# Perceiver layer: cross-attention over a long context, then gated expert layers

A Trainium2 kernel in raw Bass, and a series of changes to it. Each change is traced through the code, then its result is given.

The first stage projects the context chunk by chunk into keys, held as high and low parts, and values, all stored in DRAM, and forms the queries and the first head's early row maxima. The second stage runs one step per head: the tensor engine issues score pairs into PSUM banks 0 to 3, the scalar engine exponentiates them into `prob`, and the tensor engine accumulates value products in bank `OUT`, while GpSimd adds `prob` tiles into `pool_sum`. Between these, ring items in banks 5, 6 and 7 carry the next head's maxima, the previous head's final sum and the negated maximum; the vector engine takes each item, and `ring_at` computes the position and count that both sides wait for. Within a stage, all order between engines comes from explicit semaphores such as `st_ready`, `exp_done`, `pv_done`, `pool_added`, `ring_ready` and `ring_free`. A third stage applies the projections, the gate and the experts.

## The inputs

The reference program's inputs, by name, type and shape:

~~~text
x: float32 [1, 512, 512]
ctx_1024: float32 [1, 8192, 512]
L0_xattn_Wq: float32 [512, 512]
L0_xattn_bq: float32 [512]
L0_xattn_Wk: float32 [512, 512]
L0_xattn_bk: float32 [512]
L0_xattn_Wv: float32 [512, 512]
L0_xattn_bv: float32 [512]
L0_xattn_We: float32 [512, 512]
L0_xattn_be: float32 [512]
L0_attn_W_qkva: float32 [1536, 512]
L0_attn_gamma: float32 [512]
L0_ffn_gate_w: float32 [16, 512]
L0_ffn_w1: float32 [16, 512, 512]
L0_ffn_w2: float32 [16, 512, 512]
L0_ffn_shared_gu: float32 [1024, 512]
L0_ffn_shared_down: float32 [512, 512]
~~~

## The kernel

This version passes the check below. Parts that the changes do not touch are left out, as marked.

~~~python
from contextlib import ExitStack
import concourse.bass as bass
from concourse import mybir
F32 = mybir.dt.float32
F32R = mybir.dt.float32r
ALU = mybir.AluOpType
ACT = mybir.ActivationFunctionType
AX = mybir.AxisListType
P = 128
D = 512
KT = D // P
T = 512
TT = T // P
S = 8192
H = 16
E = D // H
HT = P // E
CH = 512
NCH = S // CH
KEYT = S // P
NG = KEYT // 4
QUARTERS = 4
QK = S // QUARTERS
NEXP = 16
TOPK = 4
LN_EPS = 1e-5
NORM_EPS = 1e-12
SCALE = float(E) ** -0.5
PASS1_GROUPS = 14
PASS1 = [("max", k // TT, k % TT) for k in range(NCH * TT)]
RING = (5, 6, 7)
ITEMS = len(PASS1) + 2
LATE_CHUNKS = (0, 1, NCH - 2, NCH - 1)
EARLY = (NCH - len(LATE_CHUNKS)) * TT
LATE = [(EARLY + n, ("max", LATE_CHUNKS[n // TT], n % TT)) for n in range(TT * len(LATE_CHUNKS))]
SUM = 2 * len(PASS1) // PASS1_GROUPS
SROWS = 3 * E + 2
PAIRS = KEYT // 2
SLOTS = 6
POOL_PAIRS = KEYT // 3
POOL_ADDS = POOL_PAIRS - 1
def slot_of(u, p):
    return (p + SLOTS // 2 * u) % SLOTS
def slot_before(u, p):
    for back in range(1, 2 * SLOTS):
# ... lines 46 to 48 left out
def pool_adds(p):
    return max([1] + [t // 3 for t in (2 * p, 2 * p + 1) if t % 3])
def number(n):
    return n + 1 if n >= SUM else n
def schedule(first, last):
    out = []
    n = len(PASS1)
    for g in range(NG):
        mine = [] if last else [("item", number(k)) + PASS1[k] for k in
                                range(min(n, g * n // PASS1_GROUPS), min(n, (g + 1) * n // PASS1_GROUPS))]
        cuts = [mine[0:1], mine[1:2], mine[2:3], mine[3:]]
        if g == 1 and not first:
            cuts[3] = cuts[3] + [("item", SUM, "sum", 0, 0)]
        if g == NG - 1 and not last:
            cuts[1] = cuts[1] + [("item", ITEMS - 1, "neg", 0, 0)]
        for b in range(2):
            out.append(("st", g, b))
            out += cuts[2 * b]
            if g > 0 or not first:
                out.append(("pv", (g - 1) % NG, b))
            out += cuts[2 * b + 1]
    return out
def ring_at(h, k):
    banks, bank = len(RING), k % len(RING)
    if isinstance(h, int) and h == H - 1:
        k = bank
    left_out = [number(n) for n in range(EARLY)] + [SUM, ITEMS + SUM]
    if isinstance(h, int) and h < 1:
        left_out = [n for n in left_out if n < (h + 1) * ITEMS + k]
    return ((h + 1) * ITEMS + k - len(left_out),
            (h + 1) * (ITEMS // banks) + k // banks - len([n for n in left_out if n % banks == bank]), bank)
def wait(eng, sem, value):
    if isinstance(value, int) and value <= 0:
        return
    eng.wait_ge(sem, value)
def perceiver_program(nc, x, ctxT, wq, bq, wk, bk, wv, bv, we, be, w_qkvaT, gamma, gate_wT, w1T, w2T,
                      sguT, sdownT, out):
    def rows(ap):
        return ap.rearrange("(k p) n -> p k n", p=P)
    kh_d = nc.dram_tensor("kh_scratch", (D, S), F32, kind="Internal").ap()
    kl_d = nc.dram_tensor("kl_scratch", (D, S), F32, kind="Internal").ap()
    qh_d = nc.dram_tensor("qh_scratch", (D, T), F32, kind="Internal").ap()
    ql_d = nc.dram_tensor("ql_scratch", (D, T), F32, kind="Internal").ap()
    v_d = nc.dram_tensor("v_scratch", (H, P, KEYT * E), F32, kind="Internal").ap()
    att_d = nc.dram_tensor("att_scratch", (D, T), F32, kind="Internal").ap()
    den_d = nc.dram_tensor("den_scratch", (D, T), F32, kind="Internal").ap()
    with ExitStack() as whole:
        def alloc(ctx):
            return (lambda name, shape, dt=F32: ctx.enter_context(nc.sbuf_tensor(name, shape, dt)))
        def sem(name):
            return whole.enter_context(nc.semaphore(name))
        sb = alloc(whole)
        psum = whole.enter_context(nc.psum_tensor("psum", [P, 8, 512], F32))
        X = sb("X", [P, TT, D])
        XN = sb("XN", [P, TT, D])
        AH = sb("AH", [P, KT, T], F32R)
        AL = sb("AL", [P, KT, T], F32R)
# ... lines 106 to 143 left out
        adds = [0]
        def row_moments_dve(eng, add=None):
            for t in range(TT):
                if add is not None:
                    adds[0] += 1
                    add(t).then_inc(dve_added, 1)
                    eng.wait_ge(dve_added, adds[0])
                ins = eng.bn_stats(stats[:, t, :], X[:, t, :])
# ... lines 152 to 154 left out
            link(eng, ins)
        def layer_norm_dve(eng, add=None):
            row_moments_dve(eng, add)
            eng.tensor_scalar(ve[:, :], mv[:, :, 1], LN_EPS, None, ALU.add).then_inc(dve_ve, 1)
            inverse_root_dve(eng)
            for t in range(TT):
# ... lines 161 to 163 left out
        def preload(eng, func):
            eng.activation(warm[:, preloads[0]:preloads[0] + 1], ident[:, 0:1], func)
            preloads[0] += 1
# ... lines 167 to 187 left out
        with ExitStack() as ctx:
# ... lines 189 to 201 left out
            FIRST = 7
            VBANK = (4, 5, 6, 4)
            WQ, WK, WV = range(3)
            ORDER = (WK, WV, WQ)
# ... lines 206 to 231 left out
            def _(eng):
                def load_w(n, w):
                    eng.dma_start(wraw[:, n, :, :], rows(w)).then_inc(s_w[n], 16)
                load_w(WK, wk)
                eng.dma_start(craw[:, 0, :, :], rows(ctxT)[:, :, 0:CH]).then_inc(s_c[0], 16)
                eng.dma_start(bcol[:, 1, :], bk).then_inc(s_kv_bias, 16)
                eng.dma_start(brow[:, 0, :], bv.to_broadcast([P, D])).then_inc(s_kv_bias, 16)
                load_w(WV, wv)
                eng.dma_start(craw[:, 1, :, :], rows(ctxT)[:, :, CH:2 * CH]).then_inc(s_c[1], 16)
                eng.dma_start(X[:, :, :], x.rearrange("(k p) n -> p k n", p=P)).then_inc(s_x, 16)
                load_w(WQ, wq)
                eng.dma_start(bcol[:, 0, :], bq).then_inc(s_small, 16)
                eng.dma_start(bcol[:, 2, :], gamma).then_inc(s_small, 16)
                eng.dma_start(brow[:, 1, :], be.to_broadcast([P, D])).then_inc(s_small, 16)
                def load_chunks(i, late):
                    for u in range(2):
                        eng.wait_ge(dve_cl, i * 2 + u - 1)
                        eng.dma_start(craw[:, u, :, :], rows(ctxT)[:, :, bass.ds((i * 2 + u) * CH, CH)])\
                           .then_inc(s_c[u], 16)
                        if not late:
                            continue
                        eng.wait_ge(s_kvst, 48 * (i * 2 + u - 1))
                        for part, src in enumerate((kh_d, kh_d, kl_d)):
                            eng.dma_start(kfirst[part * E:(part + 1) * E, u, :].bitcast(F32),
                                          src[0:E, bass.ds((i * 2 + u - 2) * CH, CH)]).then_inc(s_kf[u], 16)
                load_chunks(1, False)
                with eng.Fori(2, NCH // 2) as i:
                    load_chunks(i, True)
            @block.gpsimd
            def _(eng):
                eng.memset(ident[:, :], 0.0).then_inc(s_ident, 1)
                eng.wait_ge(s_ident, 1)
                eng.affine_select(out=ident[:, :], in_=ident[:, :], compare_op=ALU.not_equal, fill=1.0, base=0,
                                  pattern=[[-1, P]], channel_multiplier=1).then_inc(s_ident, 1)
                for n, w in enumerate(ORDER):
                    eng.wait_ge(act_wh, n + 1)
                    eng.tensor_tensor(wl[:, w, :, :], wraw[:, w, :, :], wh[:, w, :, :].bitcast(F32), ALU.subtract)\
                       .then_inc(pool_wl, 1)
                eng.wait_ge(s_qst, 32)
                for part, src in enumerate((qh_d, ql_d, qh_d)):
                    eng.dma_start(qfirst[part * E:(part + 1) * E, :].bitcast(F32), src[0:E, :]).then_inc(s_qf, 16)
                eng.wait_ge(pool_wl, 3)
                eng.dma_start(wraw[:, WQ, :, :], rows(we)).then_inc(s_we, 16)
                eng.wait_ge(we_hi, 1)
                eng.tensor_tensor(AL[:, :, :], wraw[:, WQ, :, :], AH[:, :, :].bitcast(F32), ALU.subtract)\
                   .then_inc(we_lo, 1)
            @block.scalar
            def _(eng):
                def high_w(w):
                    eng.wait_ge(s_w[w], 16)
                    eng.activation(wh[:, w, :, :], wraw[:, w, :, :], ACT.Copy).then_inc(act_wh, 1)
                def split(i, u):
                    c = i * 2 + u
                    eng.wait_ge(s_c[u], 16 * i + 16)
                    wait(eng, pe_v, 4 * (c - 1))
                    eng.activation(chi[:, u, :, :], craw[:, u, :, :], ACT.Copy).then_inc(act_ch, 1)
                def chunk(i, u, last=False, queries=False):
                    c = i * 2 + u
                    if not last:
                        split(i + u, 1 - u)
                    wait(eng, s_kvst, 48 * c)
                    for m in range(KT):
                        eng.wait_ge(pe_k, 4 * c + m + 1)
                        eng.activation(khi[:, m, :], psum[:, m, :], ACT.Identity, bias=bcol[:, 1, m:m + 1])\
                           .then_inc(act_kh, 1)
                    if queries:
                        for k in range(KT):
                            eng.wait_ge(pe_tr, k + 1)
                            eng.activation(AH[:, k, :], psum[:, k, :], ACT.Copy).then_inc(act_hi, 1)
                    cols = bass.ds(c * CH, CH)
                    eng.wait_ge(act_kh, 4 * c + 4)
                    eng.dma_start(rows(kh_d)[:, :, cols], khi[:, :, :].bitcast(F32)).then_inc(s_kvst, 16)
                    eng.wait_ge(dve_kl, 4 * c + 4)
                    eng.dma_start(rows(kl_d)[:, :, cols], klo[:, :, :].bitcast(F32)).then_inc(s_kvst, 16)
                    eng.wait_ge(dve_v, 4 * c + 4)
                    eng.dma_start(v_d.rearrange("h p n -> p h n")[:, :, bass.ds(c * 4 * E, 4 * E)],
                                  vsb[:, :, :, :].rearrange("p h t e -> p h (t e)")).then_inc(s_kvst, 16)
                high_w(WK)
                split(0, 0)
                high_w(WV)
                eng.wait_ge(s_kv_bias, 16 * 2)
                chunk(0, 0)
                eng.wait_ge(s_ident, 2)
                root_act(eng, 1)
                high_w(WQ)
                chunk(0, 1, queries=True)
                for m in range(KT):
                    eng.wait_ge(pe_q, KT)
                    eng.wait_ge(dve_q, m + 1)
                    eng.activation(AH[:, m, :], q32[:, m, :], ACT.Copy).then_inc(act_qh, 1)
                eng.wait_ge(act_qh, KT)
                eng.dma_start(rows(qh_d), AH[:, :, :].bitcast(F32)).then_inc(s_qst, 16)
                eng.wait_ge(dve_ql, KT)
                eng.dma_start(rows(ql_d), AL[:, :, :].bitcast(F32)).then_inc(s_qst, 16)
                with eng.Fori(1, NCH // 2 - 1) as i:
                    chunk(i, 0)
                    chunk(i, 1)
                eng.wait_ge(s_we, 16)
                eng.wait_ge(s_qst, 32)
                eng.activation(AH[:, :, :], wraw[:, WQ, :, :], ACT.Copy).then_inc(we_hi, 1)
                chunk(NCH // 2 - 1, 0)
                chunk(NCH // 2 - 1, 1, last=True)
                eng.wait_ge(s_kvst, 48 * NCH)
            @block.tensor
            def _(eng):
                def keys(c, u):
                    for m in range(KT):
                        wait(eng, dve_kl, 4 * (c - 1) + m + 1)
                        product3(eng, psum[:, m, :], wh[:, WK, :, :], wl[:, WK, :, :], chi[:, u, :, :], clo[:, u, :, :],
                                 slice(m * P, (m + 1) * P)).then_inc(pe_k, 1)
                def values(i, u, first=True):
                    c = i * 2 + u
                    for t in range(4):
                        if first:
                            if t == 0:
                                eng.wait_ge(s_kf[u], 48 * (i - 1))
                            wait(eng, first_taken, 4 * (c - 4) + t)
                            eng.matmul(psum[:, FIRST, :], qfirst[:, t * P:(t + 1) * P], kfirst[:, u, :],
                                       start=True, stop=True).then_inc(first_ready, 1)
                        wait(eng, dve_v, 4 * c + 1 if t == 3 else 4 * (c - 1) + (t + 1 if t else 4))
                        product3(eng, psum[:, VBANK[t], :], chi[:, u, :, :], clo[:, u, :, :], wh[:, WV, :, :],
                                 wl[:, WV, :, :], slice(t * P, (t + 1) * P)).then_inc(pe_v, 1)
                def chunk(i, u, first=True):
                    c = i * 2 + u
                    eng.wait_ge(act_ch, c + 1)
# ... lines 357 to 392 left out
            def _(eng):
                def split(c, u):
                    eng.wait_ge(act_ch, c + 1)
                    eng.tensor_tensor(clo[:, u, :, :], craw[:, u, :, :], chi[:, u, :, :].bitcast(F32), ALU.subtract)\
                       .then_inc(dve_cl, 1)
                def chunk(i, u, last=False, queries=False, first=True):
                    c = i * 2 + u
                    if not last:
                        split(c + 1, 1 - u)
                    for m in range(KT):
                        eng.wait_ge(act_kh, 4 * c + m + 1)
                        eng.scalar_tensor_tensor(out=klo[:, m, :], in0=psum[:, m, :], scalar=bcol[:, 1, m:m + 1],
                                                 in1=khi[:, m, :].bitcast(F32), op0=ALU.add, op1=ALU.subtract)\
                           .then_inc(dve_kl, 1)
                    if queries:
                        for k in range(KT):
                            eng.wait_ge(act_hi, k + 1)
                            eng.tensor_tensor(AL[:, k, :], psum[:, k, :], AH[:, k, :].bitcast(F32), ALU.subtract)\
                               .then_inc(dve_lo, 1)
                    wait(eng, s_kvst, 48 * c)
                    for t in range(4):
                        if first:
                            eng.wait_ge(first_ready, 4 * (c - 4) + t + 1)
                            eng.tensor_reduce(mx[:, t, :][:, bass.ds(c - 2, 1)], psum[:, FIRST, :], AX.X, ALU.max)\
                               .then_inc(first_taken, 1)
                        eng.wait_ge(pe_v, 4 * c + t + 1)
                        eng.tensor_tensor(vsb[:, :, t, :], psum[:, VBANK[t], :].rearrange("p (h e) -> p h e", e=E),
                                          brow[:, 0, :].rearrange("p (h e) -> p h e", e=E), ALU.add)\
                           .then_inc(dve_v, 1)
                split(0, 0)
                eng.wait_ge(s_kv_bias, 16 * 2)
                chunk(0, 0, first=False)
                eng.wait_ge(s_x, 16)
                layer_norm_dve(eng)
                chunk(0, 1, queries=True, first=False)
                eng.wait_ge(s_small, 16 * 3)
                for m in range(KT):
                    eng.wait_ge(pe_q, m + 1)
                    eng.tensor_scalar(q32[:, m, :], psum[:, m, :], bcol[:, 0, m:m + 1], SCALE,
                                      ALU.add, ALU.mult).then_inc(dve_q, 1)
                for m in range(KT):
                    eng.wait_ge(act_qh, m + 1)
                    eng.tensor_tensor(AL[:, m, :], q32[:, m, :], AH[:, m, :].bitcast(F32), ALU.subtract)\
                       .then_inc(dve_ql, 1)
                chunk(1, 0, first=False)
                chunk(1, 1, first=False)
                with eng.Fori(2, NCH // 2 - 1) as i:
                    chunk(i, 0)
                    chunk(i, 1)
                chunk(NCH // 2 - 1, 0)
                chunk(NCH // 2 - 1, 1, last=True)
        with ExitStack() as ctx:
# ... lines 445 to 458 left out
            const_c = sem("const_c")
            s_kq = [[sem(f"s_k{n}q{q}") for q in range(QUARTERS)] for n in range(2)]
            s_q1 = [sem(f"s_q1_{n}") for n in range(2)]
            s_q2 = [sem(f"s_q2_{n}") for n in range(2)]
            s_vh = [sem(f"s_vh{n}") for n in range(2)]
            st_ready = sem("st_ready")
            exp_done = sem("exp_done")
            pv_done = sem("pv_done")
            pool_added = sem("pool_added")
            ring_ready = sem("ring_ready")
            ring_free = [sem(f"ring_free{n}") for n in range(len(RING))]
            nm_zero = sem("nm_zero")
            nm_ready = sem("nm_ready")
            max_step = sem("max_step")
            sums_out = sem("sums_out")
            last_sums = sem("last_sums")
            s_xt = sem("s_xt")
            inverted = sem("inverted")
            s_attst = [sem(f"s_attst{n}") for n in range(2)]
            def taken(eng, at):
                eng.wait_ge(ring_free[at[2]], at[1] + 1)
            OUT = 4
            block = ctx.enter_context(nc.Block())
            def head_rows(ap, h):
                return ap[bass.ds(h * E, E), :]
            @block.sync
            def _(eng):
                def load_quarter(h, n, q):
                    cols = slice(q * QK, (q + 1) * QK)
                    for part, src in enumerate((kh_d, kh_d, kl_d)):
                        eng.dma_start(ks[n][part * E:(part + 1) * E, cols].bitcast(F32), head_rows(src, h)[:, cols])\
                           .then_inc(s_kq[n][q], 16)
                def load_q(h, tile, s):
                    for part, src in enumerate((qh_d, ql_d, qh_d)):
                        eng.dma_start(tile[part * E:(part + 1) * E, :].bitcast(F32), head_rows(src, h))\
                           .then_inc(s, 16)
                def load_v(h, n):
                    eng.dma_start(vh[n][:, :, :].rearrange("p t e -> p (t e)"), v_d[h, :, :]).then_inc(s_vh[n], 16)
# ... lines 497 to 507 left out
                def store(h, u):
                    taken(eng, ring_at(h + 1, SUM))
                    eng.dma_start(head_rows(att_d, h), att[u][0:E, :]).then_inc(s_attst[u], 16)
                    eng.dma_start(head_rows(den_d, h), att[u][E:2 * E, :]).then_inc(s_attst[u], 16)
                def load_outputs(xt, xd, heads, part):
                    for n in range(2):
                        eng.wait_ge(s_attst[n], 16 + 32 * len(range(n, heads, 2)))
                    eng.dma_start(xt, part(att_d)).then_inc(s_xt, 16)
                    eng.dma_start(xd, part(den_d)).then_inc(s_xt, 16)
                def step(i, u, first=False, has_next=True, has_next2=True):
                    h = i * 2 + u
                    if has_next2:
                        eng.wait_ge(nm_ready, h + 1)
                        load_q(h + 2, qmax[u], s_q1[u])
                    if has_next:
                        wait(eng, pv_done, PAIRS * h)
                        load_q(h + 1, qexp[1 - u], s_q2[1 - u])
                        load_v(h + 1, 1 - u)
                    if not has_next:
                        load_outputs(XN[:, 0:KT - 1, :], xd[:, 0:KT - 1, :], (KT - 1) * HT, lambda ap: rows(ap)[:, 0:KT - 1, :])
                    if not first:
                        store(h - 1, 1 - u)
                    if not has_next:
                        done = (HT - 1) * E
                        load_outputs(XN[0:done, KT - 1, :], xd[0:done, KT - 1, :], H - 1, lambda ap: ap[D - P:D - P + done, :])
                    if has_next2:
                        for q in range(QUARTERS):
                            eng.wait_ge(st_ready, PAIRS * h + PAIRS // QUARTERS * (q + 1))
                            load_quarter(h + 2, u, q)
                step(0, 0, first=True)
# ... lines 538 to 544 left out
            def _(eng):
                eng.memset(ones[:, :], 1.0).then_inc(const_c, 1)
                eng.memset(sel[:, :], 0.0).then_inc(const_c, 1)
                for j in range(4):
                    half = sel[:, j // 3 * E:(j // 3 + 1) * E]
                    eng.wait_ge(const_c, 2 + j)
                    eng.affine_select(out=half, in_=half, compare_op=ALU.not_equal, fill=1.0,
                                      base=-E * j, pattern=[[-1, E]], channel_multiplier=1).then_inc(const_c, 1)
                for n in range(2):
                    eng.wait_ge(const_c, 6 + n)
                    eng.memset(ks[n][3 * E:SROWS, :].bitcast(F32), 1.0).then_inc(const_c, 1)
                eng.wait_ge(const_c, 8)
                def step(h, u, use_over=True):
                    for k in range(1, POOL_PAIRS):
                        if k == 1 and use_over:
                            taken(eng, ring_at(h - 1, SUM))
                        eng.wait_ge(exp_done, h * PAIRS + (3 * k + 2) // 2 + 1)
                        tiles = [(3 * n + 1 + SLOTS * u) % (2 * SLOTS) for n in (0, k)]
                        pair = prob[:, tiles[1]:tiles[1] + 2, :]
                        if k == 1:
                            so_far = prob[:, tiles[0]:tiles[0] + 2, :]
                        else:
                            so_far = pool_sum[u][:, :, :]
                            eng.wait_ge(pool_added, h * POOL_ADDS + k - 1)
                        eng.tensor_tensor(pool_sum[u][:, :, :], so_far, pair, ALU.add).then_inc(pool_added, 1)
                step(0, 0, use_over=False)
                step(1, 1, use_over=False)
                with eng.Fori(1, H // 2) as i:
                    step(i * 2, 0)
                    step(i * 2 + 1, 1)
            @block.scalar
            def _(eng):
                def copy_out(h):
                    eng.wait_ge(pv_done, PAIRS * (h + 1))
                    eng.activation(osb[:, :], psum[:, OUT, :], ACT.Copy).then_inc(sums_out, 1)
                def step(h, u, first=False):
                    for p in range(PAIRS):
                        eng.wait_ge(st_ready, h * PAIRS + p + 1)
                        back, q = slot_before(u, p)
                        wait(eng, pv_done, h * PAIRS + p - back + 1)
                        if not (first and back > p):
                            eng.wait_ge(pool_added, (h * POOL_ADDS - (POOL_ADDS if back > p else 0)) + pool_adds(q))
                        at, b = 2 * slot_of(u, p), p % 2
                        eng.activation(prob[:, at:at + 2, :], psum[:, 2 * b:2 * b + 2, :], ACT.Exp).then_inc(exp_done, 1)
                        if p == 1 and not first:
                            copy_out(h - 1)
                step(0, 0, first=True)
                step(1, 1)
                with eng.Fori(1, H // 2) as i:
                    step(i * 2, 0)
                    step(i * 2 + 1, 1)
                copy_out(H - 1)
            @block.tensor
            def _(eng):
                def item(e, at, n, use=None, h=None):
                    _, _, kind, kc, qt = e
                    quarter, rest = divmod(kc, NCH // QUARTERS)
                    if kind == "max" and qt == 0 and rest == 0:
                        if quarter == 0:
                            eng.wait_ge(s_q1[n], 48 * use + 48)
                        eng.wait_ge(s_kq[n][quarter], 48 * use + 48)
                    if kind == "neg":
                        eng.wait_ge(nm_ready, h + 2)
                    if kind == "sum":
                        eng.wait_ge(sums_out, h)
                        eng.wait_ge(pool_added, h * POOL_ADDS)
                    bank = RING[at[2]]
                    wait(eng, ring_free[at[2]], at[1])
                    if kind == "neg":
                        for t in range(TT):
                            ins = eng.matmul(psum[3 * E:P, bank, t * P:(t + 1) * P], nm[:, t, :].bitcast(F32),
                                             ident[:, :], start=True, stop=True, tile_position=(0, 3 * E))
                    elif kind == "sum":
                        for j in range(2):
                            eng.matmul(psum[j * E:(j + 1) * E, bank, :], sel[:, j * E:(j + 1) * E], osb[:, :],
                                       start=True, stop=(j == 0), tile_position=(0, j * E))
                        for t in range(2):
                            ins = eng.matmul(psum[E:2 * E, bank, :], ones[:, :], pool_sum[n][:, t, :],
                                             start=False, stop=(t == 1), tile_position=(0, E))
                    else:
                        ins = eng.matmul(psum[:, bank, :], qmax[n][0:3 * E, qt * P:(qt + 1) * P],
                                         ks[n][0:3 * E, kc * CH:(kc + 1) * CH], start=True, stop=True)
                    ins.then_inc(ring_ready, 1)
                def summed(h, u, g, b):
                    p = 2 * g + b
                    eng.wait_ge(exp_done, h * PAIRS + p + 1)
                    for n in (2 * p, 2 * p + 1):
                        tile = prob[:, 2 * slot_of(u, p) + n % 2, :]
                        shares = [(n % 3, vh[u][:, n, :], n < 3, n >= KEYT - 3)]
                        if n % 3 == 0:
                            shares.append((3, ones[:, :], n == 0, n == KEYT - 1))
                        for j, left, start, stop in shares:
                            ins = eng.matmul(psum[j * E:(j + 1) * E, OUT, :], left, tile, start=start, stop=stop,
                                             tile_position=(0, j * E))
                    ins.then_inc(pv_done, 1)
                def step(i, u, first=False, last=False):
                    h = i * 2 + u
                    eng.wait_ge(s_q2[u], 48 * i + 48)
                    eng.wait_ge(s_vh[u], 16 * i + 16)
                    taken(eng, ring_at(-1 if first else h - 1, ITEMS - 1))
                    for e in schedule(first, last):
                        if e[0] == "st":
                            _, g, b = e
                            wait(eng, exp_done, h * PAIRS + 2 * g + b - 1)
                            for t in range(2):
                                key = (4 * g + 2 * b + t) * P
                                if first and key % QK == 0:
                                    eng.wait_ge(s_kq[0][key // QK], 48)
                                ins = eng.matmul(psum[:, 2 * b + t, :], ks[u][0:SROWS, key:key + P], qexp[u][0:SROWS, :],
                                                 start=True, stop=True)
                            ins.then_inc(st_ready, 1)
                        elif e[0] == "pv":
                            _, g, b = e
                            if g == NG - 1:
                                summed(h - 1, 1 - u, g, b)
                            else:
                                if g == 0 and b == 0:
                                    wait(eng, sums_out, h)
                                summed(h, u, g, b)
                        else:
                            item(e, ring_at(h, e[1]), 1 - u, i + u, h)
                for k, it in LATE:
                    if it[1:] == (NCH - 2, 0):
                        eng.wait_ge(s_kq[0][QUARTERS - 1], 48)
                    item(("item", number(k)) + it, ring_at(-1, number(k)), 0, 0, -1)
                item(("item", ITEMS - 1, "neg", 0, 0), ring_at(-1, ITEMS - 1), 0, h=-1)
                eng.wait_ge(const_c, 8)
                step(0, 0, first=True)
                step(0, 1)
                with eng.Fori(1, H // 2 - 1) as i:
                    step(i, 0)
                    step(i, 1)
                step(H // 2 - 1, 0)
                step(H // 2 - 1, 1, last=True)
                summed(H - 1, 1, NG - 1, 0)
                summed(H - 1, 1, NG - 1, 1)
                eng.wait_ge(sums_out, H)
                eng.wait_ge(pool_added, H * POOL_ADDS)
                for j in range(2):
                    eng.matmul(psum[P - E:P, j, :], sel[:, j * E:(j + 1) * E], osb[:, :], start=True, stop=(j == 0),
                               tile_position=(0, P - E))
                for t in range(2):
                    ins = eng.matmul(psum[P - E:P, 1, :], ones[:, :], pool_sum[1][:, t, :], start=False, stop=(t == 1),
                                     tile_position=(0, P - E))
                ins.then_inc(last_sums, 1)
            @block.vector
            def _(eng):
                eng.memset(nm[:, :, :].bitcast(F32), 0.0).then_inc(nm_zero, 1)
                for n in range(2):
                    eng.memset(att[n][:, :], 0.0).then_inc(s_attst[n], 16)
                def take(e, at, n, stores=None):
                    _, _, kind, kc, qt = e
                    src = psum[:, RING[at[2]], :]
                    eng.wait_ge(ring_ready, at[0] + 1)
                    if kind == "max":
                        ins = eng.tensor_reduce(mx[:, qt, kc:kc + 1], src, AX.X, ALU.max)
                    elif kind == "neg":
                        ins = eng.tensor_copy(qexp[n][3 * E:SROWS, :], psum[3 * E:SROWS, RING[at[2]], :])
                    else:
                        eng.wait_ge(s_attst[n], 32 * stores + 16)
                        ins = eng.tensor_copy(att[n][:, :], src[0:2 * E, :])
                    ins.then_inc(ring_free[at[2]], 1)
                def negate_max(h):
                    for k in range(len(RING)):
                        taken(eng, ring_at(h - 1, ITEMS - 2 - k))
                    eng.tensor_reduce(m4[:, :], mx[:, :, :], AX.X, ALU.max).then_inc(max_step, 1)
                    eng.wait_ge(max_step, 2 * h + 1)
                    eng.tensor_scalar(nm[:, :, 0], m4[:, :], -1.0, None, ALU.mult).then_inc(max_step, 1)
                    eng.wait_ge(max_step, 2 * h + 2)
                    eng.scalar_tensor_tensor(out=nm[:, :, 1], in0=m4[:, :], scalar=-1.0,
                                             in1=nm[:, :, 0].bitcast(F32), op0=ALU.mult, op1=ALU.subtract)\
                       .then_inc(nm_ready, 1)
                def step(i, u, first=False, last=False):
                    h = i * 2 + u
                    for e in schedule(first, last):
                        if e[0] == "item":
                            if e[2] == "neg":
                                negate_max(h + 1)
                            take(e, ring_at(h, e[1]), 1 - u, i + u - 1)
                eng.wait_ge(nm_zero, 1)
                for k, it in LATE:
                    take(("item", number(k)) + it, ring_at(-1, number(k)), 0)
                negate_max(0)
                take(("item", ITEMS - 1, "neg", 0, 0), ring_at(-1, ITEMS - 1), 0)
                step(0, 0, first=True)
                step(0, 1)
                with eng.Fori(1, H // 2 - 1) as i:
                    step(i, 0)
                    step(i, 1)
                step(H // 2 - 1, 0)
                step(H // 2 - 1, 1, last=True)
                def divide(xt, outputs, xd, denominators, n):
                    eng.reciprocal(xd, denominators).then_inc(inverted, 1)
                    eng.wait_ge(inverted, n)
                    eng.tensor_tensor(xt, outputs, xd, ALU.mult)
                eng.wait_ge(s_xt, 32)
                for k in range(KT - 1):
                    divide(XN[:, k, :], XN[:, k, :], xd[:, k, :], xd[:, k, :], k + 1)
                eng.wait_ge(s_xt, 64)
                most, rest = (XN[0:P - E, KT - 1, :], xd[0:P - E, KT - 1, :]), (XN[P - E:P, KT - 1, :], xd[P - E:P, KT - 1, :])
                divide(most[0], most[0], most[1], most[1], KT)
                eng.wait_ge(last_sums, 1)
                divide(rest[0], psum[P - E:P, 0, :], rest[1], psum[P - E:P, 1, :], KT + 1)
        with ExitStack() as ctx:
            sb3 = alloc(ctx)
# ... lines 750 to 797 left out
            NS = 6
            WA, WKV, WQ, SG, SU, SD = range(NS)
            def slot(n):
                return n % 4
            W1 = (slot(NS), slot(NS + 1))
            W2 = (slot(NS + 2), slot(NS + 3))
            OUT_WE, OUT_A, OUT_KV, OUT_Q = TT, 2 * TT, 3 * TT, 4 * TT
            OUT_LOG, OUT_G, OUT_U, OUT_D = 4 * TT + 1, 5 * TT + 1, 6 * TT + 1, 7 * TT + 1
            last_use = (OUT_A, OUT_KV, OUT_Q, OUT_G, OUT_U, OUT_D)
            block = ctx.enter_context(nc.Block())
            def split_load(eng, n, src, r):
                wait(eng, pool_bl, n - 1)
                eng.dma_start(raw[r][:, :, :], src).then_inc(s_raw[r], 16)
            def split_hi(eng, r, sl, use, used_by, count):
                eng.wait_ge(s_raw[r], 16 * use + 16)
                wait(eng, used_by, count)
                eng.activation(bh[sl][:, :, :], raw[r][:, :, :], ACT.Copy).then_inc(act_bh, 1)
            def split_lo(eng, n, r, sl):
                eng.wait_ge(act_bh, n + 1)
# ... lines 817 to 819 left out
            def _(eng):
                eng.dma_start(graw[:, :, :], rows(gate_wT)).then_inc(s_gw, 16)
                straight = [rows(w_qkvaT)[:, :, 2 * D:3 * D], rows(w_qkvaT)[:, :, D:2 * D],
                            rows(w_qkvaT)[:, :, 0:D], rows(sguT)[:, :, 0:D], rows(sguT)[:, :, D:2 * D],
                            rows(sdownT), rows(w1T[0, :, :]), rows(w1T[1, :, :]), rows(w2T[0, :, :])]
                for n, src in enumerate(straight):
                    split_load(eng, n, src, n % 2)
                with eng.Fori(0, NEXP - 2) as e:
                    split_load(eng, e * 2 + NS + 3, rows(w1T[e + 2, :, :]), (NS + 3) % 2)
                    split_load(eng, e * 2 + NS + 4, rows(w2T[e + 1, :, :]), NS % 2)
                split_load(eng, 2 * (NEXP - 2) + NS + 3, rows(w2T[NEXP - 1, :, :]), (NS + 3) % 2)
                for t in range(TT):
                    eng.wait_ge(dve_acc, TT * (NEXP - 1) + t + 1)
                    eng.dma_start(out[t * P:(t + 1) * P, :], X[:, t, :]).then_inc(s_out, 16)
                eng.wait_ge(s_out, 16 * TT)
            @block.gpsimd
            def _(eng):
                eng.memset(before[:, :, :], 0.0).then_inc(tri, 1)
                eng.wait_ge(tri, 1)
                eng.affine_select(out=before[:, :, :], in_=before[:, :, :], compare_op=ALU.is_ge, fill=1.0, base=0,
                                  pattern=[[-1, NEXP], [1, NEXP]], channel_multiplier=0).then_inc(tri, 1)
                for n in range(NS + 3):
                    split_lo(eng, n, n % 2, slot(n))
                with eng.Fori(0, NEXP // 2 - 1) as i:
                    for u in range(2):
                        n = (i * 2 + u) * 2 + NS + 3
                        split_lo(eng, n, (NS + 3) % 2, W1[u])
                        split_lo(eng, n + 1, NS % 2, W2[1 - u])
                split_lo(eng, 2 * (NEXP - 2) + NS + 3, (NS + 3) % 2, W2[1])
            @block.scalar
            def _(eng):
                def hi(n):
                    split_hi(eng, n % 2, slot(n), n // 2, pe_out, last_use[n - 4] if n >= 4 else 0)
                for k in range(KT):
                    eng.activation(hh[0][:, k, :], XN[:, k, :], ACT.Copy).then_inc(act_ah, 1)
                eng.wait_ge(s_gw, 16)
                eng.activation(gh[:, :, :], graw[:, :, :], ACT.Copy).then_inc(act_gh, 1)
                for n in (0, 1, 2, 3):
                    hi(n)
                root_act(eng, 2)
                root_act(eng, 3)
                for k in range(KT):
                    eng.wait_ge(pe_tr, KT + k + 1)
                    eng.activation(AH[:, k, :], psum[:, k, :], ACT.Copy, scale=bcol[:, 2, k:k + 1]).then_inc(act_hi, 1)
                preload(eng, ACT.Sigmoid)
                for m in range(KT):
# ... lines 866 to 870 left out
                for k in range(KT):
                    eng.wait_ge(pe_tr, 3 * KT + k + 1)
                    eng.activation(AH[:, k, :], psum[:, k, :], ACT.Copy).then_inc(act_hi, 1)
                preload(eng, ACT.Exp)
                eng.wait_ge(dve_logits, 1)
# ... lines 876 to 880 left out
                for m in range(KT):
                    eng.wait_ge(dve_gu, m + 1)
                    eng.activation(hh[1][:, m, :], y[:, m, :], ACT.Copy).then_inc(act_hs, 1)
                hi(NS + 1)
                hi(NS + 2)
                def silu(e, u):
# ... lines 887 to 893 left out
                    for m in range(KT):
                        eng.wait_ge(act_silu, KT * e + m + 1)
                        eng.activation(hh[u][:, m, :], hf[:, m, :], ACT.Copy).then_inc(act_hh, 1)
                silu(0, 0)
                def expert(e, u, w1=True):
                    if w1:
                        split_hi(eng, (NS + 3) % 2, W1[u], e + (NS + 3) // 2, pe_h, KT * (e + 1))
# ... lines 901 to 913 left out
            def _(eng):
                def weights(n):
                    eng.wait_ge(pool_bl, n + 1)
                    return bh[slot(n)], bl[slot(n)]
# ... lines 918 to 949 left out
                def first(e, u):
# ... lines 951 to 955 left out
                    for m in range(KT):
                        wait(eng, act_silu, KT * (e - 1) + m + 1)
                        ins = product3(eng, psum[:, m, :], bh[W1[u]], bl[W1[u]], AH, AL, slice(m * P, (m + 1) * P))
                        ins.then_inc(pe_h, 1)
                def second(e, u, last=False):
                    eng.wait_ge(pool_bl, e * 2 + NS + 3 - (1 if last else 0))
                    eng.wait_ge(dve_hl, KT * (e + 1))
                    eng.wait_ge(act_hh, KT * (e + 1))
# ... lines 964 to 973 left out
                for t in range(TT):
                    product3(eng, psum[:, 4 + t, :], hh[1], hl[1], h_, l_, slice(t * P, (t + 1) * P),
                             ready=(act_hs, dve_hs, 0)).then_inc(pe_out, 1)
                def expert(e, u, last=False):
                    if not last:
                        first(e + 1, 1 - u)
                    second(e, u, last)
# ... lines 981 to 1036 left out
                def over_experts(ap):
                    return ap.unsqueeze(2).to_broadcast([P, TT, NEXP])
# ... lines 1039 to 1096 left out
def kernel(**inputs):
# ... lines 1098 to 1100 left out
    def columns(v):
        return np.ascontiguousarray(np.asarray(v).reshape(KT, P).T)
    def transposed(a):
        return np.ascontiguousarray(np.swapaxes(np.asarray(a), -1, -2))
# ... lines 1105 to 1118 left out
    for name, a in laid_out.items():
        a = np.ascontiguousarray(a)
        arrays[name + "_dram"] = a
        args.append(nc.dram_tensor(name + "_dram", a.shape, mybir.dt.from_np(a.dtype), kind="ExternalInput").ap())
    args.append(nc.dram_tensor("out_dram", (T, D), F32, kind="ExternalOutput").ap())
# ... lines 1124 to 1127 left out
~~~

## The check

Each version is built for the chip and then run in the instruction-level simulator with its race detector on. The run must end, and the outputs must be finite and agree with the reference within bounds. A version can fail by a data race (a PSUM bank conflict among them), a semaphore race, a deadlock, NaN or inf, wrong values, a read of memory that it has not written, or a refusal by the build. The simulator fills memory that was never written with NaN and refuses most reads of bytes that still belong to an earlier tile.

## Change 1, to the kernel above

~~~diff
--- before.py
+++ after.py
@@ -61,12 +61,8 @@
             cuts[3] = cuts[3] + [("item", SUM, "sum", 0, 0)]
         if g == NG - 1 and not last:
             cuts[1] = cuts[1] + [("item", ITEMS - 1, "neg", 0, 0)]
-        for b in range(2):
-            out.append(("st", g, b))
-            out += cuts[2 * b]
-            if g > 0 or not first:
-                out.append(("pv", (g - 1) % NG, b))
-            out += cuts[2 * b + 1]
+        pv = [("pv", (g - 1) % NG, b) for b in range(2)] if g > 0 or not first else []
+        out += [("st", g, 0)] + cuts[0] + [("st", g, 1)] + cuts[1] + cuts[2] + pv + cuts[3]
     return out
 def ring_at(h, k):
     banks, bank = len(RING), k % len(RING)
~~~

The change reorders each group in `schedule` so that both score products and three cuts of ring items are issued first, then both value products. Two things are to be checked: whether the waits among `st_ready`, `exp_done`, `pv_done` and `pool_added` remain free of a cycle, and whether `copy_out` still reads bank `OUT` between one head's last product and the next head's first.

`("st", g, b)` issues pair p = 2g + b once `exp_done` reaches `h * PAIRS + p - 1`, so the exponentials through p - 2, which read the same banks, are done. By `slot_of`, pair p inherits its slot from a pair q at least five back, also across a head boundary. Before either score of group g, products through pair 2g - 3 have been issued; pairs 2g and 2g + 1 need no product nearer than 2g - 5 and 2g - 4. The pool add awaited for q needs exponentials no later than q + 2 and the preceding step's sum. The value products need pairs 2g - 2 and 2g - 1, scored a group earlier. The cuts keep their order, so every wait points backwards.

In step h, group 0 issues only products 30 and 31 of head h - 1, bringing `pv_done` to `PAIRS * h`. `copy_out(h - 1)` waits for that, behind exponential 1, whose score precedes both. Head h's first product comes in group 1 behind `wait(eng, sums_out, h)`, which h copies satisfy. `OUT` is read between the two.

Verdict: it passes the check.

Result: the version passed the check.

## Change 2, on top of change 1

~~~diff
--- before.py
+++ after.py
@@ -33,7 +33,7 @@
 LATE_CHUNKS = (0, 1, NCH - 2, NCH - 1)
 EARLY = (NCH - len(LATE_CHUNKS)) * TT
 LATE = [(EARLY + n, ("max", LATE_CHUNKS[n // TT], n % TT)) for n in range(TT * len(LATE_CHUNKS))]
-SUM = 2 * len(PASS1) // PASS1_GROUPS
+SUM = 4 * len(PASS1) // PASS1_GROUPS
 SROWS = 3 * E + 2
 PAIRS = KEYT // 2
 SLOTS = 6
@@ -57,7 +57,7 @@
         mine = [] if last else [("item", number(k)) + PASS1[k] for k in
                                 range(min(n, g * n // PASS1_GROUPS), min(n, (g + 1) * n // PASS1_GROUPS))]
         cuts = [mine[0:1], mine[1:2], mine[2:3], mine[3:]]
-        if g == 1 and not first:
+        if g == 3 and not first:
             cuts[3] = cuts[3] + [("item", SUM, "sum", 0, 0)]
         if g == NG - 1 and not last:
             cuts[1] = cuts[1] + [("item", ITEMS - 1, "neg", 0, 0)]
@@ -239,20 +239,19 @@
                 eng.dma_start(bcol[:, 0, :], bq).then_inc(s_small, 16)
                 eng.dma_start(bcol[:, 2, :], gamma).then_inc(s_small, 16)
                 eng.dma_start(brow[:, 1, :], be.to_broadcast([P, D])).then_inc(s_small, 16)
-                def load_chunks(i, late):
+                def load_chunks(i, keys):
                     for u in range(2):
                         eng.wait_ge(dve_cl, i * 2 + u - 1)
                         eng.dma_start(craw[:, u, :, :], rows(ctxT)[:, :, bass.ds((i * 2 + u) * CH, CH)])\
                            .then_inc(s_c[u], 16)
-                        if not late:
-                            continue
-                        eng.wait_ge(s_kvst, 48 * (i * 2 + u - 1))
-                        for part, src in enumerate((kh_d, kh_d, kl_d)):
-                            eng.dma_start(kfirst[part * E:(part + 1) * E, u, :].bitcast(F32),
-                                          src[0:E, bass.ds((i * 2 + u - 2) * CH, CH)]).then_inc(s_kf[u], 16)
-                load_chunks(1, False)
+                        if keys:
+                            eng.wait_ge(s_kvst, 48 * (i * 2 + u - 1))
+                            for part, src in enumerate((kh_d, kh_d, kl_d)):
+                                eng.dma_start(kfirst[part * E:(part + 1) * E, u, :].bitcast(F32),
+                                              src[0:E, bass.ds((i * 2 + u - 2) * CH, CH)]).then_inc(s_kf[u], 16)
+                load_chunks(1, keys=False)
                 with eng.Fori(2, NCH // 2) as i:
-                    load_chunks(i, True)
+                    load_chunks(i, keys=True)
             @block.gpsimd
             def _(eng):
                 eng.memset(ident[:, :], 0.0).then_inc(s_ident, 1)
~~~

The change moves the sum item from the second group to the fourth, raises `SUM` accordingly, and restructures `load_chunks` around a `keys` argument. Two things are to be checked: whether `ring_at` yields the true position, count and bank for every item, the lone item of step `H - 1` included, and whether `osb` and `pool_sum` stay unchanged until the later sum item has read them.

`SUM` is now 4 * 64 // 14 = 18. Group 3 holds items 13 to 17 and the sum ends its `cuts[3]`, so it is issued as number 18, and `number` makes the next item 19. `left_out` holds 0 to 48 and 66 + 18 = 84: 50 numbers, 18 of them on bank index 0. `ring_at(-1, 49)` gives position 0, and step 0, which has no sum, subtracts 84 only for numbers above 18. In step `H - 1` the sum is alone; `k = bank` is 0, giving position 16 * 66 - 50 = 1006 and count 16 * 22 - 18 = 334, exactly the items before it.

The next writer of `osb`, `copy_out(h)`, waits for products behind step h's sum on the tensor queue; the Trainium skill's page "TensorE: Matmul & The Clock Gate" states that matmuls complete in program order. The same `pool_sum` is next written in Pool's step h + 1, behind `taken(eng, ring_at(h - 1, SUM))`, there step h's sum. The only sum that head h's own adds wait for is step h - 1's, so no circle closes. `load_chunks` issues the same instructions.

Verdict: it passes the check.

Result: the version passed the check.

## Change 3, on top of change 2

~~~diff
--- before.py
+++ after.py
@@ -33,7 +33,7 @@
 LATE_CHUNKS = (0, 1, NCH - 2, NCH - 1)
 EARLY = (NCH - len(LATE_CHUNKS)) * TT
 LATE = [(EARLY + n, ("max", LATE_CHUNKS[n // TT], n % TT)) for n in range(TT * len(LATE_CHUNKS))]
-SUM = 4 * len(PASS1) // PASS1_GROUPS
+SUM = 2 * len(PASS1) // PASS1_GROUPS
 SROWS = 3 * E + 2
 PAIRS = KEYT // 2
 SLOTS = 6
@@ -57,9 +57,9 @@
         mine = [] if last else [("item", number(k)) + PASS1[k] for k in
                                 range(min(n, g * n // PASS1_GROUPS), min(n, (g + 1) * n // PASS1_GROUPS))]
         cuts = [mine[0:1], mine[1:2], mine[2:3], mine[3:]]
-        if g == 3 and not first:
+        if g == 1 and not first:
             cuts[3] = cuts[3] + [("item", SUM, "sum", 0, 0)]
-        if g == NG - 1 and not last:
+        if g == NG - 2 and not last:
             cuts[1] = cuts[1] + [("item", ITEMS - 1, "neg", 0, 0)]
         pv = [("pv", (g - 1) % NG, b) for b in range(2)] if g > 0 or not first else []
         out += [("st", g, 0)] + cuts[0] + [("st", g, 1)] + cuts[1] + cuts[2] + pv + cuts[3]
@@ -569,6 +569,9 @@
                     step(i * 2 + 1, 1)
             @block.scalar
             def _(eng):
+                eng.wait_ge(s_we, 16)
+                eng.activation(AH[:, :, :], prob[:, 0:KT, :], ACT.Copy).then_inc(we_hi, 1)
+                eng.wait_ge(we_lo, 1)
                 def copy_out(h):
                     eng.wait_ge(pv_done, PAIRS * (h + 1))
                     eng.activation(osb[:, :], psum[:, OUT, :], ACT.Copy).then_inc(sums_out, 1)
@@ -643,8 +646,6 @@
                             wait(eng, exp_done, h * PAIRS + 2 * g + b - 1)
                             for t in range(2):
                                 key = (4 * g + 2 * b + t) * P
-                                if first and key % QK == 0:
-                                    eng.wait_ge(s_kq[0][key // QK], 48)
                                 ins = eng.matmul(psum[:, 2 * b + t, :], ks[u][0:SROWS, key:key + P], qexp[u][0:SROWS, :],
                                                  start=True, stop=True)
                             ins.then_inc(st_ready, 1)
@@ -658,9 +659,7 @@
                                 summed(h, u, g, b)
                         else:
                             item(e, ring_at(h, e[1]), 1 - u, i + u, h)
-                for k, it in LATE:
-                    if it[1:] == (NCH - 2, 0):
-                        eng.wait_ge(s_kq[0][QUARTERS - 1], 48)
+                for k, it in enumerate(PASS1):
                     item(("item", number(k)) + it, ring_at(-1, number(k)), 0, 0, -1)
                 item(("item", ITEMS - 1, "neg", 0, 0), ring_at(-1, ITEMS - 1), 0, h=-1)
                 eng.wait_ge(const_c, 8)
@@ -717,7 +716,7 @@
                                 negate_max(h + 1)
                             take(e, ring_at(h, e[1]), 1 - u, i + u - 1)
                 eng.wait_ge(nm_zero, 1)
-                for k, it in LATE:
+                for k, it in enumerate(PASS1):
                     take(("item", number(k)) + it, ring_at(-1, number(k)), 0)
                 negate_max(0)
                 take(("item", ITEMS - 1, "neg", 0, 0), ring_at(-1, ITEMS - 1), 0)
~~~

The change moves the sum and negation items earlier, runs all of `PASS1` before the first head, and adds a copy from `prob` into `AH`. Two things are to be checked: whether `ring_at(-1, ...)` yields counts matching the increments of `ring_ready` and `ring_free` for all of `PASS1`, and whether `prob[:, 0:KT, :]` holds written data that `AH` should receive at that copy.

`ring_at(-1, k)` subtracts every number of `left_out` below k. `SUM` is 2 * 64 // 14 = 9, so `left_out` covers all of 0 to 48, and the first 49 items of `enumerate(PASS1)` all get position 0 and count 0. The vector engine waits for `ring_ready` at 1 for each of them, and `wait` returns at once on a `ring_free` value of 0. After the first product nothing orders writes and reads of a `RING` bank over those items: a fault.

The scalar block opens with `eng.wait_ge(s_we, 16)`, a value the first stage already waited for, and then reads `prob[:, 0:KT, :]`. `prob` is written by the `ACT.Exp` activation in `step`, later on the same queue. Nothing in this stage has written those tiles; their bytes still belong to first-stage buffers, and the read is refused. On a chip, `AH`, holding the high part of `we`, would receive unrelated bits.

This comes before the ring fault: the first max item must wait for `s_q1` and `s_kq`, raised only by this stage's loads.

Verdict: it reads memory that it has not written, or goes out of bounds.

Result: the version read memory that it had not written, or went out of bounds.

~~~text
RuntimeError: Attempt to read data for sbuf tensor prob (id: 40) accessed memory that's potentially conflicting with
  - chi (line 93, 
~~~

## Change 4, on top of change 2

~~~diff
--- before.py
+++ after.py
@@ -460,6 +460,7 @@
             exp_done = sem("exp_done")
             pv_done = sem("pv_done")
             pool_added = sem("pool_added")
+            folded = sem("folded")
             ring_ready = sem("ring_ready")
             ring_free = [sem(f"ring_free{n}") for n in range(len(RING))]
             nm_zero = sem("nm_zero")
@@ -473,6 +474,7 @@
             def taken(eng, at):
                 eng.wait_ge(ring_free[at[2]], at[1] + 1)
             OUT = 4
+            FOLD_AT = ("st", 2, 1)
             block = ctx.enter_context(nc.Block())
             def head_rows(ap, h):
                 return ap[bass.ds(h * E, E), :]
@@ -602,7 +604,7 @@
                         eng.wait_ge(nm_ready, h + 2)
                     if kind == "sum":
                         eng.wait_ge(sums_out, h)
-                        eng.wait_ge(pool_added, h * POOL_ADDS)
+                        eng.wait_ge(folded, h)
                     bank = RING[at[2]]
                     wait(eng, ring_free[at[2]], at[1])
                     if kind == "neg":
@@ -613,9 +615,8 @@
                         for j in range(2):
                             eng.matmul(psum[j * E:(j + 1) * E, bank, :], sel[:, j * E:(j + 1) * E], osb[:, :],
                                        start=True, stop=(j == 0), tile_position=(0, j * E))
-                        for t in range(2):
-                            ins = eng.matmul(psum[E:2 * E, bank, :], ones[:, :], pool_sum[n][:, t, :],
-                                             start=False, stop=(t == 1), tile_position=(0, E))
+                        ins = eng.matmul(psum[E:2 * E, bank, :], ones[:, :], pool_sum[n][:, 0, :],
+                                         start=False, stop=True, tile_position=(0, E))
                     else:
                         ins = eng.matmul(psum[:, bank, :], qmax[n][0:3 * E, qt * P:(qt + 1) * P],
                                          ks[n][0:3 * E, kc * CH:(kc + 1) * CH], start=True, stop=True)
@@ -674,13 +675,12 @@
                 summed(H - 1, 1, NG - 1, 0)
                 summed(H - 1, 1, NG - 1, 1)
                 eng.wait_ge(sums_out, H)
-                eng.wait_ge(pool_added, H * POOL_ADDS)
+                eng.wait_ge(folded, H)
                 for j in range(2):
                     eng.matmul(psum[P - E:P, j, :], sel[:, j * E:(j + 1) * E], osb[:, :], start=True, stop=(j == 0),
                                tile_position=(0, P - E))
-                for t in range(2):
-                    ins = eng.matmul(psum[P - E:P, 1, :], ones[:, :], pool_sum[1][:, t, :], start=False, stop=(t == 1),
-                                     tile_position=(0, P - E))
+                ins = eng.matmul(psum[P - E:P, 1, :], ones[:, :], pool_sum[1][:, 0, :], start=False, stop=True,
+                                 tile_position=(0, P - E))
                 ins.then_inc(last_sums, 1)
             @block.vector
             def _(eng):
@@ -709,9 +709,15 @@
                     eng.scalar_tensor_tensor(out=nm[:, :, 1], in0=m4[:, :], scalar=-1.0,
                                              in1=nm[:, :, 0].bitcast(F32), op0=ALU.mult, op1=ALU.subtract)\
                        .then_inc(nm_ready, 1)
+                def fold(h, n):
+                    eng.wait_ge(pool_added, (h + 1) * POOL_ADDS)
+                    eng.tensor_tensor(pool_sum[n][:, 0, :], pool_sum[n][:, 0, :], pool_sum[n][:, 1, :], ALU.add)\
+                       .then_inc(folded, 1)
                 def step(i, u, first=False, last=False):
                     h = i * 2 + u
                     for e in schedule(first, last):
+                        if e == FOLD_AT and not first:
+                            fold(h - 1, 1 - u)
                         if e[0] == "item":
                             if e[2] == "neg":
                                 negate_max(h + 1)
@@ -732,6 +738,7 @@
                     eng.reciprocal(xd, denominators).then_inc(inverted, 1)
                     eng.wait_ge(inverted, n)
                     eng.tensor_tensor(xt, outputs, xd, ALU.mult)
+                fold(H - 1, 1)
                 eng.wait_ge(s_xt, 32)
                 for k in range(KT - 1):
                     divide(XN[:, k, :], XN[:, k, :], xd[:, k, :], xd[:, k, :], k + 1)
~~~

The change has the vector engine add the two halves of `pool_sum` in a new `fold`, so the sum item multiplies one tile instead of two. Two things are to be checked: whether `fold` runs after the head's last pool add and before that `pool_sum` is reused, and whether each wait on `folded` matches the folds issued by then, without a deadlock, through the final head.

`fold(h - 1, 1 - u)` stands at `("st", 2, 1)` of step h and waits for `pool_added` at 20h, the last of head h - 1's twenty adds; 1 - u is that head's buffer. The sum's matmuls follow `eng.wait_ge(folded, h)`. The buffer is next written in Pool's step h + 1, behind `taken(eng, ring_at(h - 1, SUM))`, there step h's sum. Adds, fold, read and reuse form one chain. The single `ones` matmul with `start=False` accumulates onto the `sel` product in its quadrant, so both halves are counted.

Steps 1 to 15 each contain the entry once, the last included, because `schedule` emits every `st`; `fold(H - 1, 1)` makes 16. Step h's sum needs h and the tail needs `H`, which is 16. On the vector queue the fold in group 2 precedes the take of the sum in group 3, so it never waits for an item that waits for it. Head h - 1's adds need its own exponentials and step h - 2's sum, all fed by work before step h. Before the final fold every ring item has been taken.

Verdict: it passes the check.

Result: the version passed the check.
